# Moving two thirds of the W_qkv low-part split from the Vector engine to GpSimd, with one semaphore per part

A Trainium2 kernel in raw Bass, reviewed for correctness before it was run.

## The reference

~~~python
import numpy as np
import jax
import jax.numpy as jnp
def _softmax(x, axis=-1):
    return jax.nn.softmax(x, axis=axis)
def _gelu(x):
    return jax.nn.gelu(x, approximate=True)
def _silu(x):
    return jax.nn.silu(x)
def _sigmoid(x):
    return jax.nn.sigmoid(x)
def _layernorm(x, axis=-1, eps=1e-05):
    m = jnp.mean(x, axis=axis, keepdims=True)
    v = jnp.var(x, axis=axis, keepdims=True)
    return (x - m) / jnp.sqrt(v + eps)
def _scatter_add(tgt, idx, src, axis=0):
    return tgt.at[idx].add(src)
def _segment_sum(src, seg, n):
    return jax.ops.segment_sum(src, seg, n)
kernel_name = 'mk_cond_resid_d2_seqx_r4_178309'
def setup_inputs(seed: int=0):
    np.random.seed(seed)
    _w = jnp.asarray
    def _rec_inputs():
        import jax
        import jax.numpy as jnp
        _rk = jax.random.key(seed)
        x = 8.748e-05 + 1 * jax.random.normal(jax.random.fold_in(_rk, 1), (128, 64, 512), jnp.float32)
        _lenS = 64 - jax.random.randint(jax.random.fold_in(_rk, 7), (128,), 0, max(1, 64 // 4) + 1, jnp.int32)
        _lenS2 = 64 - jax.random.randint(jax.random.fold_in(_rk, 8), (128,), 0, max(1, 64 // 4) + 1, jnp.int32)
        cond_2048 = -9.80646e-05 + 1.00041 * jax.random.normal(jax.random.fold_in(_rk, 11), (128, 512), jnp.float32)
        return (x, cond_2048)
    x, cond_2048 = _rec_inputs()
    def _L0_cond_setup():
        import jax, jax.numpy as jnp
        import numpy as np
        DT = 0.01
        EPSILON = 0.08
        ALPHA = 0.7
        BETA = 0.8
        CLAMP = 20.0
        B, T, N = (64, 128, 512)
        def _derivative(q, p, drive, coupling, bias):
            i_couple = jnp.tanh(q) @ coupling.T
            dq = q - q ** 3 / 3.0 - p + drive + i_couple + bias
            dp = EPSILON * (q + ALPHA - BETA * p)
            return (dq, dp)
        def _rk4_step(q, p, drive, coupling, bias):
            dq1, dp1 = _derivative(q, p, drive, coupling, bias)
            dq2, dp2 = _derivative(q + 0.5 * DT * dq1, p + 0.5 * DT * dp1, drive, coupling, bias)
            dq3, dp3 = _derivative(q + 0.5 * DT * dq2, p + 0.5 * DT * dp2, drive, coupling, bias)
            dq4, dp4 = _derivative(q + DT * dq3, p + DT * dp3, drive, coupling, bias)
            q_next = q + DT / 6.0 * (dq1 + 2 * dq2 + 2 * dq3 + dq4)
            p_next = p + DT / 6.0 * (dp1 + 2 * dp2 + 2 * dp3 + dp4)
            q_next = jnp.clip(q_next, -CLAMP, CLAMP)
            p_next = jnp.clip(p_next, -CLAMP, CLAMP)
            return (q_next, p_next)
        key = jax.random.key(seed)
        k1, k2, k3, k4 = jax.random.split(key, 4)
        return {'q0': jax.random.normal(k1, (B, N), dtype=jnp.float32), 'p0': jax.random.normal(k2, (B, N), dtype=jnp.float32), 'input_drive_seq': jax.random.normal(k3, (B, T, N), dtype=jnp.float32), 'coupling': jax.random.normal(k4, (N, N), dtype=jnp.float32) * 0.01, 'bias': jnp.zeros((N,), dtype=jnp.float32)}
    _L0_cond_all = _L0_cond_setup()
    _L0_cond_in = {k: v for k, v in _L0_cond_all.items() if k in ('coupling', 'bias')}
    del _L0_cond_all
    def _L1_cond_setup():
        import jax, jax.numpy as jnp
        import numpy as np
        HEADS = 16
        EPS = 1e-06
        def _rms_norm(x, g):
            xf = x.astype(jnp.float32)
            y = xf * jax.lax.rsqrt(jnp.mean(xf * xf, axis=-1, keepdims=True) + EPS)
            return y.astype(x.dtype) * g
        key = jax.random.key(seed)
        ks = jax.random.split(key, 6)
        b, n, dim, emb_dim = (4, 512, 512, 512)
        d_head = dim // HEADS
        return {'x': jax.random.normal(ks[0], (b, n, dim), jnp.float32), 'emb': jax.random.normal(ks[1], (b, 1, emb_dim), jnp.float32), 'W_emb': jax.random.normal(ks[2], (emb_dim, 2 * dim), jnp.float32) * emb_dim ** (-0.5), 'b_emb': jnp.zeros((2 * dim,), jnp.float32), 'g_norm': jnp.ones((dim,), jnp.float32), 'W_qkv': jax.random.normal(ks[3], (dim, 3 * dim), jnp.float32) * dim ** (-0.5), 'g_q': jnp.ones((d_head,), jnp.float32), 'g_k': jnp.ones((d_head,), jnp.float32), 'W_out': jax.random.normal(ks[4], (dim, dim), jnp.float32) * dim ** (-0.5)}
    _L1_cond_all = _L1_cond_setup()
    _L1_cond_in = {k: v for k, v in _L1_cond_all.items() if k in ('W_emb', 'b_emb', 'g_norm', 'W_qkv', 'g_q', 'g_k', 'W_out')}
    del _L1_cond_all
    return {'x': x, 'cond_2048': cond_2048, 'L0_cond_coupling': _L0_cond_in['coupling'], 'L0_cond_bias': _L0_cond_in['bias'], 'L1_cond_W_emb': _L1_cond_in['W_emb'], 'L1_cond_b_emb': _L1_cond_in['b_emb'], 'L1_cond_g_norm': _L1_cond_in['g_norm'], 'L1_cond_W_qkv': _L1_cond_in['W_qkv'], 'L1_cond_g_q': _L1_cond_in['g_q'], 'L1_cond_g_k': _L1_cond_in['g_k'], 'L1_cond_W_out': _L1_cond_in['W_out']}
def reference(x, cond_2048, L0_cond_coupling, L0_cond_bias, L1_cond_W_emb, L1_cond_b_emb, L1_cond_g_norm, L1_cond_W_qkv, L1_cond_g_q, L1_cond_g_k, L1_cond_W_out):
    import jax
    import jax.numpy as jnp
    def _L0_cond_ref(q0, p0, input_drive_seq, coupling, bias):
        import jax, jax.numpy as jnp
        import numpy as np
        DT = 0.01
        EPSILON = 0.08
        ALPHA = 0.7
        BETA = 0.8
        CLAMP = 20.0
        B, T, N = (64, 128, 512)
        def _derivative(q, p, drive, coupling, bias):
            i_couple = jnp.tanh(q) @ coupling.T
            dq = q - q ** 3 / 3.0 - p + drive + i_couple + bias
            dp = EPSILON * (q + ALPHA - BETA * p)
            return (dq, dp)
        def _rk4_step(q, p, drive, coupling, bias):
            dq1, dp1 = _derivative(q, p, drive, coupling, bias)
            dq2, dp2 = _derivative(q + 0.5 * DT * dq1, p + 0.5 * DT * dp1, drive, coupling, bias)
            dq3, dp3 = _derivative(q + 0.5 * DT * dq2, p + 0.5 * DT * dp2, drive, coupling, bias)
            dq4, dp4 = _derivative(q + DT * dq3, p + DT * dp3, drive, coupling, bias)
            q_next = q + DT / 6.0 * (dq1 + 2 * dq2 + 2 * dq3 + dq4)
            p_next = p + DT / 6.0 * (dp1 + 2 * dp2 + 2 * dp3 + dp4)
            q_next = jnp.clip(q_next, -CLAMP, CLAMP)
            p_next = jnp.clip(p_next, -CLAMP, CLAMP)
            return (q_next, p_next)
        drive_tbn = jnp.swapaxes(input_drive_seq, 0, 1)
        def scan_fn(carry, drive):
            q, p = carry
            q, p = _rk4_step(q, p, drive, coupling, bias)
            return ((q, p), q)
        (_, _), q_trace_tbn = jax.lax.scan(scan_fn, (q0, p0), drive_tbn)
        return jnp.swapaxes(q_trace_tbn, 0, 1)
    def _L1_cond_ref(x, emb, W_emb, b_emb, g_norm, W_qkv, g_q, g_k, W_out):
        import jax, jax.numpy as jnp
        import numpy as np
        HEADS = 16
        EPS = 1e-06
        def _rms_norm(x, g):
            xf = x.astype(jnp.float32)
            y = xf * jax.lax.rsqrt(jnp.mean(xf * xf, axis=-1, keepdims=True) + EPS)
            return y.astype(x.dtype) * g
        b, n, dim = x.shape
        h = HEADS
        d = dim // h
        scale_shift = emb @ W_emb + b_emb
        scale, shift = jnp.split(scale_shift, 2, axis=-1)
        xn = _rms_norm(x, g_norm) * (1.0 + scale) + shift
        qkv = xn @ W_qkv
        qkv = qkv.reshape(b, n, 3, h, d)
        q, k, v = jnp.moveaxis(qkv, 2, 0)
        q = jnp.swapaxes(q, 1, 2)
        k = jnp.swapaxes(k, 1, 2)
        v = jnp.swapaxes(v, 1, 2)
        q = _rms_norm(q, g_q)
        k = _rms_norm(k, g_k)
        logits = jnp.einsum('bhqd,bhkd->bhqk', q, k) * d ** (-0.5)
        attn = jax.nn.softmax(logits, axis=-1)
        o = jnp.einsum('bhqk,bhkd->bhqd', attn, v)
        o = jnp.swapaxes(o, 1, 2).reshape(b, n, dim)
        return o + o @ W_out
    x = x + _L0_cond_ref(cond_2048, cond_2048, x, L0_cond_coupling, L0_cond_bias)
    x = x + _L1_cond_ref(x, cond_2048[:, None, :], L1_cond_W_emb, L1_cond_b_emb, L1_cond_g_norm, L1_cond_W_qkv, L1_cond_g_q, L1_cond_g_k, L1_cond_W_out)
    return x
_drawn_inputs = setup_inputs
def setup_inputs(seed=0):
    import zlib
    import numpy as np
    out = dict(_drawn_inputs(seed))
    spreads = {'L0_cond_bias': (0.0, 0.1),
     'L1_cond_b_emb': (0.0, 0.1),
     'L1_cond_g_norm': (1.0, 0.2),
     'L1_cond_g_q': (1.0, 0.6),
     'L1_cond_g_k': (1.0, 0.6)}
    factors = {}
    for name, (base, spread) in spreads.items():
        noise = np.random.default_rng([zlib.crc32(name.encode()), seed]).standard_normal(out[name].shape)
        drawn = base * np.exp(spread * noise) if base else spread * noise
        out[name] = jnp.asarray(drawn.astype(out[name].dtype))
    for name, factor in factors.items():
        out[name] = (out[name] * factor).astype(out[name].dtype)
    return out
~~~

## The kernel before

This version passed the check below.

Parts that the change does not touch are left out, as marked.

~~~python
from contextlib import ExitStack
import numpy as np
import concourse.bass as bass
from concourse import mybir
F32 = mybir.dt.float32
F32R = mybir.dt.float32r
I32 = mybir.dt.int32
ALU = mybir.AluOpType
ACT = mybir.ActivationFunctionType
AX = mybir.AxisListType
P = 128
DT, EPSILON, ALPHA, BETA, CLAMP = 0.01, 0.08, 0.7, 0.8, 20.0
HEADS, EPS = 16, 1e-6
STAGES = 4
P_SHIFT = ALPHA / BETA
def rk4_weights():
    q1, q2, q3, q4, p, drive = np.eye(6)
    half = 0.5 * DT
    def dp(q, p_stage):
        return EPSILON * (q - BETA * p_stage)
    p2 = p + half * dp(q1, p)
    p3 = p + half * dp(q2, p2)
# ... lines 23 to 32 left out
def fhn_attention_kernel(nc, x, cond, coupling, bias, w_emb, b_emb, g_norm, w_qkv, g_q, g_k, w_out, out):
    B, T, N = x.shape
    C = N // P
    D = N // HEADS
    HG = P // D
    G = HEADS // HG
    HP = HEADS // 2
    PAIRS = B * T // P
    assert B == P and 2 * T == P and C * P == N and G == C
    A_STEP, BASE, P_NEXT = rk4_weights()
    Q1, Q2, Q3, Q4, PP, DR = range(6)
    NEWTON_STEPS = 3
    ROOT_OPS = 4 + 3 * NEWTON_STEPS
    COMBOS = 11
    x1_scratch = nc.dram_tensor("x1_scratch", (B, T, N), F32, kind="Internal").ap()
    qk_scratch = nc.dram_tensor("qk_scratch", (B, T, 2 * N), F32, kind="Internal").ap()
    v_scratch = nc.dram_tensor("v_scratch", (B, 2, T, N), F32, kind="Internal").ap()
    with ExitStack() as ctx:
        def sb(name, shape, dt=F32):
            return ctx.enter_context(nc.sbuf_tensor(name, shape, dt))
        def sem(name):
            return ctx.enter_context(nc.semaphore(name))
        psum = ctx.enter_context(nc.psum_tensor("psum", [P, 8, 512], F32))
# ... lines 56 to 72 left out
        couple_lo = sb("couple_lo", [P, C, N], F32R)
        wqkv_hi = sb("wqkv_hi", [P, C, 3 * N], F32R)
        wqkv_lo = sb("wqkv_lo", [P, C, 3 * N], F32R)
        wout_hi = sb("wout_hi", [P, C, N], F32R)
        wout_lo = sb("wout_lo", [P, C, N], F32R)
# ... lines 78 to 93 left out
        sq_dump = condT[:, :, :].rearrange("p c n -> p (c n)")
        sumsq = sb("sumsq", [P, 1])
        sumsq_eps = sb("sumsq_eps", [P, 1])
        minus_half = sb("minus_half", [P, 1])
        eps_col = sb("eps_col", [P, 1])
        rms = sb("rms", [P, 1])
        xg = sb("xg", [P, N])
        xn = sb("xn", [P, N])
        xnT_hi = sb("xnT_hi", [P, C, P], F32R)
        xnT_lo = sb("xnT_lo", [P, C, P], F32R)
        head_sum = sb("head_sum", [P, 2 * HEADS])
        head_eps = sb("head_eps", [P, 2 * HEADS])
        head_half = sb("head_half", [P, 2 * HEADS])
        head_rms = sb("head_rms", [P, 2 * HEADS])
        head_tmp = sb("head_tmp", [P, 2 * HEADS])
        qk_row = sb("qk_row", [P, 2 * N])
        v_row = sb("v_row", [P, 2, N])
        staged = stage_w[:, :, :].rearrange("p c n -> p (c n)")
        staged_out = wout_f32[:, :, :].rearrange("p c n -> p (c n)")
        qk_in = [staged[:, 2 * k * N:2 * (k + 1) * N] for k in range(2)]
        v_in = [staged[:, (4 + 2 * k) * N:(6 + 2 * k) * N].rearrange("p (b n) -> p b n", b=2) for k in range(2)]
        qk_sq = v_row[:, :, :].rearrange("p e n -> p (e n)")
        qk_norm = qk_row
        KT_diag = staged[:, 8 * N:12 * N].rearrange("p (g b h k) -> p g b h k", g=G, b=2, h=HG)
        PT = base_all[:, 0:2 * N].rearrange("p (h n) -> p h n", h=HP)
        shifted = base_all[:, 2 * N:4 * N].rearrange("p (h k) -> p h k", h=HEADS)
        probs = staged_out[:, 0:2 * N].rearrange("p (h k) -> p h k", h=HEADS)
        y_row = [staged_out[:, (2 + k) * N:(3 + k) * N] for k in range(2)]
        x1_in = [sb(f"x1_in{k}", [P, N]) for k in range(2)]
        QT = sb("QT", [P, G, P])
        neg_max = sb("neg_max", [P, HEADS])
        row_sum = sb("row_sum", [P, HEADS])
        row_rcp = sb("row_rcp", [P, HEADS])
        resid = q[0:2]
        o_row, y_copy, oT_hi, oT_lo = xn, xg, xnT_hi, xnT_lo
        cond_in, couple_in, wqkv_in, wout_in, wemb_in, rows_in, gcols_in = (
            sem(n) for n in ("cond_in", "couple_in", "wqkv_in", "wout_in", "wemb_in", "rows_in", "gcols_in"))
        ident_zero, ident_ready, zeros_ready = sem("ident_zero"), sem("ident_ready"), sem("zeros_ready")
        coupT_ready, coup_hi_ready, coup_split = sem("coupT_ready"), sem("coup_hi_ready"), sem("coup_split")
        condT_done, condT_copied = sem("condT_done"), sem("condT_copied")
        emb_done, emb_read, emb_step = sem("emb_done"), sem("emb_read"), sem("emb_step")
        wqkv_hi_ready, wqkv_split = sem("wqkv_hi_ready"), sem("wqkv_split")
        wout_hi_ready, wout_split = sem("wout_hi_ready"), sem("wout_split")
        bias_ready, gqk_ready, gqk_step = sem("bias_ready"), sem("gqk_ready"), sem("gqk_step")
        q_ready, qT_ready, tanh_hi_ready, tanh_ready, tanh_lo_ready, coupled = (
            sem(n) for n in ("q_ready", "qT_ready", "tanh_hi_ready", "tanh_ready", "tanh_lo_ready", "coupled"))
        sq_ready, cube_ready, b_ready, combos = sem("sq_ready"), sem("cube_ready"), sem("b_ready"), sem("combos")
        drive_ready, drive_s_ready, p_s_ready, q1_s_ready = (
            sem(n) for n in ("drive_ready", "drive_s_ready", "p_s_ready", "q1_s_ready"))
        pd_ready, base_ready, qk_copied = sem("pd_ready"), sem("base_ready"), sem("qk_copied")
        x_loaded = [sem(f"x_loaded{k}") for k in range(2)]
        x1_ready, x1_stored, sumsq_ready, rms_ready, xg_ready, xn_ready, xnT_ready = (
            sem(n) for n in ("x1_ready", "x1_stored", "sumsq_ready", "rms_ready", "xg_ready", "xn_ready", "xnT_ready"))
        xnT_hi_ready, xnT_lo_ready, qkv_done = sem("xnT_hi_ready"), sem("xnT_lo_ready"), sem("qkv_done")
        half_ready, sumsq_eps_ready = sem("half_ready"), sem("sumsq_eps_ready")
        v_ready, qk_stored, v_stored = sem("v_ready"), sem("qk_stored"), sem("v_stored")
        qk_loaded, v_loaded, x1_loaded, y_stored = (
            [sem(f"{n}{k}") for k in range(2)] for n in ("qk_loaded", "v_loaded", "x1_loaded", "y_stored"))
        QKT_ready, QT_copied, KT_copied, S_ready, max_ready, shifted_ready, probs_ready = (
            sem(n) for n in ("QKT_ready", "QT_copied", "KT_copied", "S_ready", "max_ready", "shifted_ready", "probs_ready"))
        qk_sq_ready, qk_sum_ready, qk_root, qkn_ready = (
            sem(n) for n in ("qk_sq_ready", "qk_sum_ready", "qk_root", "qkn_ready"))
        sum_ready, rcp_ready, PT_ready, PT_copied, O_ready, o_ready, oT_ready = (
            sem(n) for n in ("sum_ready", "rcp_ready", "PT_ready", "PT_copied", "O_ready", "o_ready", "oT_ready"))
        oT_hi_ready, oT_lo_ready, Y_ready, Y_copied, resid_ready, y_ready = (
            sem(n) for n in ("oT_hi_ready", "oT_lo_ready", "Y_ready", "Y_copied", "resid_ready", "y_ready"))
        coupling_nat = stage_w[:, :, 0:N]
        wemb_nat = [wout_f32[:, :, :], qk_row[:, :].rearrange("p (c n) -> p c n", n=N), v_row[:, :, :]]
        wqkv_nat = stage_w[:, :, :]
        def rows(t):
            return bass.ds(t, 1)
        block = ctx.enter_context(nc.Block())
        @block.sync
        def _(sp):
            sp.dma_start(coupling_nat, coupling.rearrange("(c n) m -> n c m", c=C)).then_inc(couple_in, 16)
            sp.dma_start(q[1][:, :], cond).then_inc(cond_in, 16)
            sp.dma_start(x_in[0][:, :], x[:, 0, :]).then_inc(x_loaded[0], 16)
            sp.dma_start(x_in[1][:, :], x[:, 1, :]).then_inc(x_loaded[1], 16)
            sp.dma_start(bias_row[:, :], bias.partition_broadcast(P)).then_inc(rows_in, 16)
            sp.dma_start(gs_row[:, :], g_norm.partition_broadcast(P)).then_inc(rows_in, 16)
            sp.dma_start(emb_bias[:, :], b_emb.partition_broadcast(P)).then_inc(rows_in, 16)
            wemb_rows = w_emb.rearrange("(c p) n -> p c n", c=C)
            sp.dma_start(wemb_nat[0], wemb_rows[:, :, 0:N]).then_inc(wemb_in, 16)
# ... lines 177 to 181 left out
            sp.wait_ge(coupT_ready, C)
            sp.dma_start(wqkv_nat, w_qkv.rearrange("(c p) n -> p c n", c=C)).then_inc(wqkv_in, 16)
            sp.wait_ge(emb_done, 1)
            sp.dma_start(wout_f32[:, :, :], w_out.rearrange("(c p) n -> p c n", c=C)).then_inc(wout_in, 16)
# ... lines 186 to 243 left out
                    sp.wait_ge(O_ready, i)
                    sp.wait_ge(resid_ready, i)
                load_vx(i + 1, 1 - k)
                if store:
                    store_y(i - 2, k)
            steady(0, 0, first=True, store=False)
            steady(1, 1, store=False)
            with sp.Fori(1, PAIRS // 2 - 2) as m:
                for k in range(2):
                    steady(m * 2 + k, k)
            for i in range(PAIRS - 4, PAIRS - 1):
                steady(i, i % 2, qk=False)
            for i in range(PAIRS - 3, PAIRS):
                store_y(i, i % 2)
            for k in range(2):
                sp.wait_ge(y_stored[k], 16 * (PAIRS // 2))
        @block.tensor
        def _(pe):
            def couple(n):
                for c in range(C):
                    if c == 0:
                        pe.wait_ge(tanh_hi_ready, n + 1)
                    pe.matmul(ps_couple, tanh_hi[:, c * P:(c + 1) * P], couple_hi[:, c, :], start=(c == 0), stop=False)
                for c in range(C):
                    pe.matmul(ps_couple, tanh_hi[:, c * P:(c + 1) * P], couple_lo[:, c, :], start=False, stop=False)
                for c in range(C):
                    if c == 0:
                        pe.wait_ge(tanh_lo_ready, n + 1)
                    mm = pe.matmul(ps_couple, tanh_lo[:, c * P:(c + 1) * P], couple_hi[:, c, :], start=False, stop=(c == C - 1))
                mm.then_inc(coupled, 1)
            def transpose_q(src, ready, count):
                pe.wait_ge(ready, count)
                for c in range(C):
                    mm = pe.transpose(ps_qT[:, c * P:(c + 1) * P], src[:, c * P:(c + 1) * P], ident[:, :])
                mm.then_inc(qT_ready, 1)
            PRODUCTS = [(a, w, c) for a, w in ((xnT_hi, wqkv_hi), (xnT_hi, wqkv_lo), (xnT_lo, wqkv_hi)) for c in range(C)]
            def project(t, lo, hi):
                for j in range(lo, hi):
                    part, r = divmod(j, len(PRODUCTS))
                    a, w, c = PRODUCTS[r]
                    if isinstance(t, int) and t == 0 and r == 0:
                        pe.wait_ge(wqkv_split, part + 1)
                        if part < 2:
                            pe.wait_ge(emb_read, 2)
                    if j == 0:
                        pe.wait_ge(xnT_lo_ready, t + 1)
                        if not (isinstance(t, int) and t == 0):
                            pe.wait_ge(qk_copied, t)
                    if r == 0 and part == 2 and not (isinstance(t, int) and t == 0):
                        pe.wait_ge(v_ready, t)
                    mm = pe.matmul(ps_qkv[part], a[:, c, :], w[:, c, part * N:(part + 1) * N],
                                   start=(r == 0), stop=(r == len(PRODUCTS) - 1))
                    if r == len(PRODUCTS) - 1:
                        mm.then_inc(qkv_done, 1)
            def transpose_xn(t):
                pe.wait_ge(xn_ready, t + 1)
                for c in range(C):
                    mm = pe.transpose(ps_xnT[:, c * P:(c + 1) * P], xn[:, c * P:(c + 1) * P], ident[:, :])
                mm.then_inc(xnT_ready, 1)
            pe.wait_ge(ident_ready, 1)
            pe.wait_ge(couple_in, 16)
            for c in range(C):
                for g in range(C):
                    mm = pe.transpose(psum[:, c, g * P:(g + 1) * P], coupling_nat[:, g, c * P:(c + 1) * P], ident[:, :])
                mm.then_inc(coupT_ready, 1)
            pe.wait_ge(cond_in, 16)
            for c in range(C):
                mm = pe.transpose(psum[:, 4, c * P:(c + 1) * P], q[1][:, c * P:(c + 1) * P], ident[:, :])
            mm.then_inc(condT_done, 1)
            pe.wait_ge(coup_split, C)
            transpose_q(q[0], q_ready, 1)
            def embed(j):
                half, c = divmod(j, C)
                if j == 0:
                    pe.wait_ge(wemb_in, 48)
                    pe.wait_ge(condT_copied, 1)
                w = wemb_nat[0][:, c, :] if half == 0 else wemb_nat[1 + c // 2][:, c % 2, :]
                mm = pe.matmul(psum[:, 5 + half, :], condT[:, c, :], w,
                               start=(c == 0), stop=(c == C - 1))
                if c == C - 1:
                    mm.then_inc(emb_done, 1)
            BEFORE, AFTER = (5, 5, 5, 5), (5, 2, 5, 4)
            FIRST = (BEFORE[2] + AFTER[2] + BEFORE[3] + AFTER[3], 36 - BEFORE[1] - AFTER[1], 0, BEFORE[2] + AFTER[2])
# ... lines 327 to 442 left out
        def _(act):
# ... lines 444 to 500 left out
            act.wait_ge(coup_split, C)
            def step(t, last, fill_two, fill_one, two_first=False, first=False, between=None):
                n = t * STAGES
                tanh(n)
# ... lines 505 to 509 left out
                scale_q1(t, 2, 3)
                if between:
                    between(0)
                square_q(n + 1, q[1][:, :])
                tanh(n + 1)
                scale_q1(t, 3, 4)
                if between:
                    between(1)
                if fill_two:
                    copy_qk(t - 2, two_first)
                square_q(n + 2, q[2][:, :])
                tanh(n + 2)
                if fill_one:
                    split_xnT(t - 1)
                if between:
                    between(2)
                if fill_two:
                    copy_v(t - 2, two_first)
                square_q(n + 3, q[3][:, :])
                tanh(n + 3)
                if not last:
                    scale_p(t + 1, 0, 1)
                    scale_drive(t + 1)
                    scale_p(t + 1, 1, 3)
            def hi_wqkv(part):
                cols = slice(part * N, (part + 1) * N)
                act.wait_ge(wqkv_in, 16)
                act.activation(wqkv_hi[:, :, cols], wqkv_nat[:, :, cols], ACT.Copy).then_inc(wqkv_hi_ready, 1)
            step(0, False, False, False, first=True)
            step(1, False, False, True, between=hi_wqkv)
            step(2, False, True, True, two_first=True)
            step(3, False, True, True)
# ... lines 542 to 554 left out
            def copy_KT(i):
                act.wait_ge(QKT_ready, i + 1)
                for h in range(HG):
                    r = slice(h * D, (h + 1) * D)
                    o = act.activation(KT_diag[r, :, :, h, :], ps_KT[r, :].rearrange("p (g b k) -> p g b k", g=G, b=2), ACT.Copy)
                o.then_inc(KT_copied, 1)
# ... lines 561 to 567 left out
            def exp(i, first=False):
# ... lines 569 to 571 left out
                for half in range(2):
                    h = slice(half * HP, (half + 1) * HP)
                    act.wait_ge(shifted_ready, 2 * i + half + 1)
                    act.activation(probs[:, h, :], shifted[:, h, :], ACT.Exp).then_inc(probs_ready, 1)
# ... lines 576 to 622 left out
        def _(dve):
# ... lines 624 to 627 left out
            def tanh_split(n):
                dve.wait_ge(tanh_ready, n + 1)
                dve.tensor_tensor(tanh_lo[:, :], ps_tanh, tanh_hi[:, :].bitcast(F32), ALU.subtract).then_inc(tanh_lo_ready, 1)
            def b_of(n, s):
                dve.wait_ge(cube_ready, n + 1)
                stt(b_term[:, :], ps_cube, -A_STEP[s] / 3.0, base[s][:, :], ALU.mult, ALU.add).then_inc(b_ready, 1)
            def combine(dst, src, w, add):
                return stt(dst[:, :], src[:, :], w, add[:, :], ALU.mult, ALU.add)
            def next_q(n, s, dst, done):
                dve.wait_ge(b_ready, n + 1)
                dve.wait_ge(coupled, n + 1)
                stt(dst[:, :], ps_couple, A_STEP[s], b_term[:, :], ALU.mult, ALU.add).then_inc(done, 1)
            def norm_x(t):
                dve.wait_ge(rms_ready, t + 1)
                stt(xg[:, :], x1[:, :], rms[:, 0:1], gs_row[:, :], ALU.mult, ALU.mult).then_inc(xg_ready, 1)
            def split_xnT(t):
                dve.wait_ge(xnT_hi_ready, t + 1)
                flat = "p c n -> p (c n)"
                dve.tensor_tensor(xnT_lo[:, :, :].rearrange(flat), ps_xnT, xnT_hi[:, :, :].bitcast(F32).rearrange(flat),
                                  ALU.subtract).then_inc(xnT_lo_ready, 1)
            dve.wait_ge(cond_in, 16)
            dve.tensor_copy(q[0][:, :], q[1][:, :]).then_inc(q_ready, 1)
            dve.tensor_scalar(p_state[:, :], q[1][:, :], -P_SHIFT, None, ALU.add).then_inc(combos, 1)
            dve.wait_ge(rows_in, 48)
            dve.tensor_scalar(bias_row[:, :], bias_row[:, :], -P_SHIFT, None, ALU.add).then_inc(bias_ready, 1)
            for c in range(C):
                dve.wait_ge(coup_hi_ready, c + 1)
                dve.tensor_tensor(couple_lo[:, c, :], psum[:, c, :], couple_hi[:, c, :].bitcast(F32), ALU.subtract).then_inc(coup_split, 1)
            def scale_and_shift():
                dve.wait_ge(emb_done, 2)
                dve.tensor_tensor(shift_row[:, :], psum[:, 6, :], emb_bias[:, N:2 * N], ALU.add).then_inc(emb_read, 1)
                dve.tensor_tensor(emb_bias[:, 0:N], psum[:, 5, :], emb_bias[:, 0:N], ALU.add).then_inc(emb_read, 1)
                dve.wait_ge(emb_read, 2)
                stt(gs_row[:, :], emb_bias[:, 0:N], 1.0, gs_row[:, :], ALU.add, ALU.mult).then_inc(emb_step, 1)
                dve.wait_ge(emb_step, 1)
                dve.tensor_scalar(gs_row[:, :], gs_row[:, :], float(np.sqrt(N)), None, ALU.mult).then_inc(emb_step, 1)
                dve.wait_ge(emb_step, 2)
            def head_gains():
                dve.wait_ge(gcols_in, 16 * 2 * HG)
                dve.tensor_tensor(gqk_col[:, :], gq_col[:, :], gk_col[:, :], ALU.mult).then_inc(gqk_step, 1)
                dve.wait_ge(gqk_step, 1)
                dve.tensor_scalar(gqk_col[:, :], gqk_col[:, :], float(D) * float(D) ** -0.5, None, ALU.mult).then_inc(gqk_ready, 1)
            def lo_wqkv(part):
                cols = slice(part * N, (part + 1) * N)
                dve.wait_ge(wqkv_hi_ready, part + 1)
                dve.tensor_tensor(wqkv_lo[:, :, cols], wqkv_nat[:, :, cols], wqkv_hi[:, :, cols].bitcast(F32),
                                  ALU.subtract).then_inc(wqkv_split, 1)
            def step(t, fill_one, between=(None,) * STAGES):
                n = t * STAGES
                c0 = COMBOS * t + 1
                dve.wait_ge(combos, c0)
                dve.tensor_scalar(p_sum[:, :], p_state[:, :], P_NEXT[PP], None, ALU.mult).then_inc(combos, 1)
                dve.wait_ge(combos, c0 + 1)
                dve.wait_ge(q_ready, n + 1)
                combine(p_sum, q[0], P_NEXT[Q1], p_sum).then_inc(combos, 1)
                tanh_split(n)
                cube(n, q[0][:, :])
                dve.wait_ge(base_ready, 4 * t + 1)
                b_of(n, 0)
                if between[0]:
                    between[0]()
                next_q(n, 0, q[1], q_ready)
                dve.wait_ge(q_ready, n + 2)
                dve.wait_ge(combos, c0 + 2)
                combine(p_sum, q[1], P_NEXT[Q2], p_sum).then_inc(combos, 1)
                cube(n + 1, q[1][:, :])
                tanh_split(n + 1)
                dve.wait_ge(base_ready, 4 * t + 2)
                b_of(n + 1, 1)
                if fill_one:
                    norm_x(t - 1)
                dve.wait_ge(base_ready, 4 * t + 3)
                combine(base[2], q[1], BASE[2][Q2], base[2]).then_inc(combos, 1)
                if between[1]:
                    between[1]()
                next_q(n + 1, 1, q[2], q_ready)
                dve.wait_ge(combos, c0 + 3)
                dve.wait_ge(q_ready, n + 3)
                combine(p_sum, q[2], P_NEXT[Q3], p_sum).then_inc(combos, 1)
                cube(n + 2, q[2][:, :])
                tanh_split(n + 2)
                dve.wait_ge(combos, c0 + 4)
                b_of(n + 2, 2)
                if fill_one:
                    split_xnT(t - 1)
                dve.wait_ge(base_ready, 4 * t + 4)
                combine(base[3], q[1], BASE[3][Q2], base[3]).then_inc(combos, 1)
                if between[2]:
                    between[2]()
                next_q(n + 2, 2, q[3], q_ready)
                dve.wait_ge(q_ready, n + 4)
                dve.wait_ge(combos, c0 + 5)
                combine(p_sum, q[3], P_NEXT[Q4], p_sum).then_inc(combos, 1)
                cube(n + 3, q[3][:, :])
                dve.wait_ge(combos, c0 + 7)
                dve.wait_ge(p_s_ready, 4 * t + 4)
                dve.tensor_scalar(p_state[:, :], p_sum[:, :], CLAMP - P_SHIFT, -CLAMP - P_SHIFT, ALU.min, ALU.max).then_inc(combos, 1)
                dve.wait_ge(combos, c0 + 6)
                combine(base[3], q[2], BASE[3][Q3], base[3]).then_inc(combos, 1)
                tanh_split(n + 3)
                dve.wait_ge(combos, c0 + 9)
                combine(base[3], q[3], BASE[3][Q4], base[3]).then_inc(combos, 1)
                dve.wait_ge(combos, c0 + 10)
                b_of(n + 3, 3)
                if between[3]:
                    between[3]()
                next_q(n + 3, 3, qraw, combos)
                dve.wait_ge(combos, c0 + 11)
                if fill_one:
                    dve.wait_ge(x1_ready, t)
                dve.tensor_scalar(q[0][:, :], qraw[:, :], CLAMP, -CLAMP, ALU.min, ALU.max).then_inc(q_ready, 1)
            step(0, False, between=(head_gains, None, None, None))
            step(1, True, between=(scale_and_shift, lambda: lo_wqkv(0), lambda: lo_wqkv(1), lambda: lo_wqkv(2)))
            with dve.Fori(1, T // 2) as m:
                for k in range(2):
                    step(m * 2 + k, True)
            norm_x(T - 1)
            split_xnT(T - 1)
            dve.wait_ge(wout_hi_ready, 1)
            dve.tensor_tensor(wout_lo[:, :, :], wout_f32[:, :, :], wout_hi[:, :, :].bitcast(F32), ALU.subtract).then_inc(wout_split, 1)
            def sum_qk(i):
                dve.wait_ge(qk_sq_ready, i + 1)
                dve.tensor_reduce(head_sum[:, :], qk_sq.rearrange("p (h d) -> p h d", d=D), AX.X, ALU.add).then_inc(qk_sum_ready, 1)
            def head_root(i, lo=0, hi=ROOT_OPS):
                r0 = ROOT_OPS * i
                for j in range(lo, hi):
                    if j == 0:
                        dve.wait_ge(qk_sum_ready, i + 1)
                        o = dve.tensor_scalar(head_eps[:, :], head_sum[:, :], D * EPS, None, ALU.add)
                    elif j == 1:
                        o = dve.tensor_scalar(head_half[:, :], head_sum[:, :], D * EPS, -0.5, ALU.add, ALU.mult)
                    elif j == 2:
                        dve.wait_ge(qk_root, r0 + 1)
                        o = dve.tensor_scalar(head_tmp[:, :].bitcast(I32), head_eps[:, :].bitcast(I32), 1, None,
                                              ALU.logical_shift_right)
                    elif j == 3:
                        dve.wait_ge(qk_root, r0 + 3)
                        if not (isinstance(i, int) and i == 0):
                            dve.wait_ge(qkn_ready, i)
                        o = dve.tensor_scalar(head_rms[:, :].bitcast(I32), head_tmp[:, :].bitcast(I32), -1.0,
                                              float(0x5F3759DF), ALU.mult, ALU.add)
                    else:
                        dve.wait_ge(qk_root, r0 + j)
                        if j % 3 == 1:
                            o = dve.tensor_tensor(head_tmp[:, :], head_rms[:, :], head_rms[:, :], ALU.mult)
                        elif j % 3 == 2:
                            o = dve.tensor_tensor(head_tmp[:, :], head_tmp[:, :], head_half[:, :], ALU.mult)
                        else:
                            o = stt(head_rms[:, :], head_tmp[:, :], 1.5, head_rms[:, :], ALU.add, ALU.mult)
                    o.then_inc(qk_root, 1)
            S = ps_S.rearrange("p (h k) -> p h k", k=T)
            halves = [slice(half * HP, (half + 1) * HP) for half in range(2)]
            def row_max(i, half):
                h = halves[half]
# ... lines 782 to 802 left out
            def split_oT(i):
                dve.wait_ge(oT_hi_ready, i + 1)
                flat = "p c n -> p (c n)"
                dve.tensor_tensor(oT_lo[:, :, :].rearrange(flat), ps_O, oT_hi[:, :, :].bitcast(F32).rearrange(flat),
                                  ALU.subtract).then_inc(oT_lo_ready, 1)
            def pair(i, score=True, root=True, first=False):
                def small(lo, hi):
# ... lines 810 to 850 left out
        def _(pool):
# ... lines 852 to 860 left out
            def add_q1(t, s):
                if s == 0:
                    pool.wait_ge(q_ready, 4 * t + 1)
                    src = q[0]
                else:
                    pool.wait_ge(q1_s_ready, 3 * t + s)
                    src = q1_s[s - 1]
                pool.wait_ge(pd_ready, 4 * t + s + 1)
                add(base[s], base[s], src).then_inc(base_ready, 1)
            def make_drive(t, k, m, first=False):
                pool.wait_ge(x_loaded[k], 16 * m + 16)
                if not first:
                    pool.wait_ge(drive_s_ready, t)
                add(drive, x_in[k], bias_row).then_inc(drive_ready, 1)
            def make_x1(t, k, first=False):
                pool.wait_ge(q_ready, 4 * t + 5)
                if not first:
                    pool.wait_ge(x1_stored, 16 * t)
                add(x1, x_in[k], q[0]).then_inc(x1_ready, 1)
            def rms_x(t, first=False):
                pool.wait_ge(sumsq_ready, t + 1)
                if first:
                    pool.wait_ge(half_ready, 2)
                pool.tensor_tensor(sumsq_eps[:, :], sumsq[:, :], eps_col[:, :], ALU.add).then_inc(sumsq_eps_ready, 1)
                pool.wait_ge(sumsq_eps_ready, t + 1)
                pool.tensor_tensor(rms[:, :], sumsq_eps[:, :], minus_half[:, :], ALU.pow).then_inc(rms_ready, 1)
            def shift_x(t, first=False):
                pool.wait_ge(xg_ready, t + 1)
                if not first:
                    pool.wait_ge(xnT_ready, t)
                add(xn, xg, shift_row).then_inc(xn_ready, 1)
            pool.memset(ident[:, :], 0.0).then_inc(ident_zero, 1)
            pool.wait_ge(ident_zero, 1)
            pool.affine_select(out=ident[:, :], in_=ident[:, :], compare_op=ALU.not_equal, fill=1.0,
                               base=0, pattern=[[-1, P]], channel_multiplier=1).then_inc(ident_ready, 1)
            pool.memset(minus_half[:, :], -0.5).then_inc(half_ready, 1)
            pool.memset(eps_col[:, :], N * EPS).then_inc(half_ready, 1)
            pool.wait_ge(bias_ready, 1)
            make_drive(0, 0, 0, first=True)
            add_p(0, 0)
            add_p(0, 1)
            def step(t, k, m, last, fill_one, x_first=False):
                add_q1(t, 0)
                if fill_one:
                    make_x1(t - 1, 1 - k, x_first)
                add_q1(t, 1)
                if fill_one:
                    rms_x(t - 1, x_first)
                add_p(t, 2)
                add_q1(t, 2)
                if fill_one:
                    if x_first:
                        pool.wait_ge(emb_read, 2)
                    shift_x(t - 1, x_first)
                add_p(t, 3, first=not fill_one)
                add_q1(t, 3)
                if not last:
                    make_drive(t + 1, 1 - k, m + k)
                    add_p(t + 1, 0)
                    add_p(t + 1, 1)
            step(0, 0, 0, False, False)
            pool.wait_ge(emb_done, 2)
            pool.memset(v_row[:, :, :], 0.0).then_inc(zeros_ready, 1)
            step(1, 1, 0, False, True, x_first=True)
            with pool.Fori(1, T // 2 - 1) as m:
                for k in range(2):
                    step(m * 2 + k, k, m, False, True)
            step(T - 2, 0, T // 2 - 1, False, True)
            step(T - 1, 1, T // 2 - 1, True, True)
            make_x1(T - 1, 1)
            rms_x(T - 1)
            shift_x(T - 1)
            pool.wait_ge(wqkv_split, 3)
            pool.memset(KT_diag[:, :, :, :, :], 0.0).then_inc(zeros_ready, 1)
            def residual(i, k, m, fresh=False):
                pool.wait_ge(o_ready, i + 1)
                if not fresh:
                    pool.wait_ge(y_ready, i - 1)
                pool.wait_ge(x1_loaded[k], 16 * m + 16)
                add(resid[k], o_row, x1_in[k]).then_inc(resid_ready, 1)
            def add_y(i, k, m, fresh=False):
                pool.wait_ge(resid_ready, i + 1)
                pool.wait_ge(Y_copied, i + 1)
                if not fresh:
                    pool.wait_ge(y_stored[k], 16 * m)
                pool.tensor_tensor(y_row[k], resid[k][:, :], y_copy[:, :], ALU.add).then_inc(y_ready, 1)
            def norm_qk(i, k, first=False):
                pool.wait_ge(qk_root, ROOT_OPS * (i + 1))
                if not first:
                    pool.wait_ge(QKT_ready, i)
                pool.tensor_tensor(qk_norm[:, :].rearrange("p (h d) -> p h d", d=D), qk_in[k].rearrange("p (h d) -> p h d", d=D),
                                   head_rms[:, :].unsqueeze(2).to_broadcast([P, 2 * HEADS, D]), ALU.mult).then_inc(qkn_ready, 1)
            norm_qk(0, 0, first=True)
            norm_qk(1, 1)
            norm_qk(2, 0)
            def pair(i, k, m, fresh=False):
                residual(i, k, m, fresh=isinstance(i, int) and i == 1)
                norm_qk(i + 3, 1 - k)
                add_y(i - 1, 1 - k, m - 1 + k, fresh)
            residual(0, 0, 0, fresh=True)
            norm_qk(3, 1)
            pair(1, 1, 0, fresh=True)
            pair(2, 0, 1, fresh=True)
            pair(3, 1, 1)
            with pool.Fori(2, PAIRS // 2 - 2) as m:
                for k in range(2):
                    pair(m * 2 + k, k, m)
            pair(PAIRS - 4, 0, PAIRS // 2 - 2)
            for i in range(PAIRS - 3, PAIRS):
                residual(i, i % 2, i // 2)
                add_y(i - 1, (i - 1) % 2, (i - 1) // 2)
            add_y(PAIRS - 1, 1, PAIRS // 2 - 1)
_INS = ["x", "cond_2048", "L0_cond_coupling", "L0_cond_bias", "L1_cond_W_emb", "L1_cond_b_emb", "L1_cond_g_norm",
        "L1_cond_W_qkv", "L1_cond_g_q", "L1_cond_g_k", "L1_cond_W_out"]
def kernel(**inputs):
# ... lines 976 to 981 left out
    for name in _INS:
        a = _np.ascontiguousarray(inputs[name])
        arrays[f"in_{name}"] = a
        args.append(nc.dram_tensor(f"in_{name}", a.shape, _mybir.dt.from_np(a.dtype), kind="ExternalInput").ap())
    shape = inputs["x"].shape
    args.append(nc.dram_tensor("out_0", shape, _mybir.dt.float32, kind="ExternalOutput").ap())
# ... lines 988 to 991 left out
~~~

## The change

The projection weights are held as a high and a low float32r part, and the low part is a subtraction done during time step 1. The Vector engine carries the critical chain of that step, so it keeps only part 0 (the query columns), and GpSimd computes parts 1 and 2 at the end of its own step 1. Because two engines now produce the parts, `wqkv_split` becomes a list of three semaphores, one per part. The projection waits for the part it reads, and the `KT_diag` memset waits for all three before it clears the staging memory.

~~~diff
--- before.py
+++ after.py
@@ -131,9 +131,10 @@
         ident_zero, ident_ready, zeros_ready = sem("ident_zero"), sem("ident_ready"), sem("zeros_ready")
         coupT_ready, coup_hi_ready, coup_split = sem("coupT_ready"), sem("coup_hi_ready"), sem("coup_split")
         condT_done, condT_copied = sem("condT_done"), sem("condT_copied")
         emb_done, emb_read, emb_step = sem("emb_done"), sem("emb_read"), sem("emb_step")
-        wqkv_hi_ready, wqkv_split = sem("wqkv_hi_ready"), sem("wqkv_split")
+        wqkv_hi_ready = sem("wqkv_hi_ready")
+        wqkv_split = [sem(f"wqkv_split{part}") for part in range(3)]
         wout_hi_ready, wout_split = sem("wout_hi_ready"), sem("wout_split")
         bias_ready, gqk_ready, gqk_step = sem("bias_ready"), sem("gqk_ready"), sem("gqk_step")
         q_ready, qT_ready, tanh_hi_ready, tanh_ready, tanh_lo_ready, coupled = (
             sem(n) for n in ("q_ready", "qT_ready", "tanh_hi_ready", "tanh_ready", "tanh_lo_ready", "coupled"))
@@ -281,9 +282,9 @@
                 for j in range(lo, hi):
                     part, r = divmod(j, len(PRODUCTS))
                     a, w, c = PRODUCTS[r]
                     if isinstance(t, int) and t == 0 and r == 0:
-                        pe.wait_ge(wqkv_split, part + 1)
+                        pe.wait_ge(wqkv_split[part], 1)
                         if part < 2:
                             pe.wait_ge(emb_read, 2)
                     if j == 0:
                         pe.wait_ge(xnT_lo_ready, t + 1)
@@ -666,13 +667,12 @@
                 dve.wait_ge(gcols_in, 16 * 2 * HG)
                 dve.tensor_tensor(gqk_col[:, :], gq_col[:, :], gk_col[:, :], ALU.mult).then_inc(gqk_step, 1)
                 dve.wait_ge(gqk_step, 1)
                 dve.tensor_scalar(gqk_col[:, :], gqk_col[:, :], float(D) * float(D) ** -0.5, None, ALU.mult).then_inc(gqk_ready, 1)
-            def lo_wqkv(part):
-                cols = slice(part * N, (part + 1) * N)
-                dve.wait_ge(wqkv_hi_ready, part + 1)
-                dve.tensor_tensor(wqkv_lo[:, :, cols], wqkv_nat[:, :, cols], wqkv_hi[:, :, cols].bitcast(F32),
-                                  ALU.subtract).then_inc(wqkv_split, 1)
+            def lo_wqkv():
+                dve.wait_ge(wqkv_hi_ready, 1)
+                dve.tensor_tensor(wqkv_lo[:, :, 0:N], wqkv_nat[:, :, 0:N], wqkv_hi[:, :, 0:N].bitcast(F32),
+                                  ALU.subtract).then_inc(wqkv_split[0], 1)
             def step(t, fill_one, between=(None,) * STAGES):
                 n = t * STAGES
                 c0 = COMBOS * t + 1
                 dve.wait_ge(combos, c0)
@@ -736,9 +736,9 @@
                 if fill_one:
                     dve.wait_ge(x1_ready, t)
                 dve.tensor_scalar(q[0][:, :], qraw[:, :], CLAMP, -CLAMP, ALU.min, ALU.max).then_inc(q_ready, 1)
             step(0, False, between=(head_gains, None, None, None))
-            step(1, True, between=(scale_and_shift, lambda: lo_wqkv(0), lambda: lo_wqkv(1), lambda: lo_wqkv(2)))
+            step(1, True, between=(scale_and_shift, lo_wqkv, None, None))
             with dve.Fori(1, T // 2) as m:
                 for k in range(2):
                     step(m * 2 + k, True)
             norm_x(T - 1)
@@ -898,8 +898,13 @@
             pool.wait_ge(bias_ready, 1)
             make_drive(0, 0, 0, first=True)
             add_p(0, 0)
             add_p(0, 1)
+            def lo_wqkv(part):
+                cols = slice(part * N, (part + 1) * N)
+                pool.wait_ge(wqkv_hi_ready, part + 1)
+                pool.tensor_tensor(wqkv_lo[:, :, cols], wqkv_nat[:, :, cols], wqkv_hi[:, :, cols].bitcast(F32),
+                                   ALU.subtract).then_inc(wqkv_split[part], 1)
             def step(t, k, m, last, fill_one, x_first=False):
                 add_q1(t, 0)
                 if fill_one:
                     make_x1(t - 1, 1 - k, x_first)
@@ -915,8 +920,11 @@
                 add_p(t, 3, first=not fill_one)
                 add_q1(t, 3)
                 if not last:
                     make_drive(t + 1, 1 - k, m + k)
+                if x_first:
+                    lo_wqkv(1)
+                    lo_wqkv(2)
                     add_p(t + 1, 0)
                     add_p(t + 1, 1)
             step(0, 0, 0, False, False)
             pool.wait_ge(emb_done, 2)
@@ -929,9 +937,10 @@
             step(T - 1, 1, T // 2 - 1, True, True)
             make_x1(T - 1, 1)
             rms_x(T - 1)
             shift_x(T - 1)
-            pool.wait_ge(wqkv_split, 3)
+            for part in range(3):
+                pool.wait_ge(wqkv_split[part], 1)
             pool.memset(KT_diag[:, :, :, :, :], 0.0).then_inc(zeros_ready, 1)
             def residual(i, k, m, fresh=False):
                 pool.wait_ge(o_ready, i + 1)
                 if not fresh:
~~~

## The check

The check is the build for the chip, then a run in the instruction-level simulator with its race detector on. The run must end, and the outputs must be finite and agree with the reference within bounds. The ways it can end:

A. it passes
B. a data race: two accesses to the same memory (SBUF, PSUM or DRAM) that nothing orders, a PSUM bank conflict among them
C. a semaphore race: a wait that different increments can meet, or an increment or clear that is not ordered with a wait and can change what the wait sees
D. deadlock or hang: instructions wait on each other for ever, whether the build finds the cycle, the simulator stops, or the run times out
E. NaN or inf turns up in an output or on the way
F. wrong values: finite, but they differ from the reference by more than the check allows
G. a read of memory that was never written or still holds another tile's data, or an access out of bounds
H. the build refuses the kernel: no space, an operand or instruction that the hardware rules do not allow, or a check of the builder such as low-precision accumulation
I. the chip stops the program with an error

## The review, before the run

**The new subtraction.** GpSimd's `lo_wqkv(part)` waits on `wqkv_hi_ready >= part + 1`. The ScalarE helper `hi_wqkv` raises that semaphore once per part, in order, after `act.wait_ge(wqkv_in, 16)`. The operands `wqkv_nat`, `wqkv_hi` and `wqkv_lo` are all in SBUF, so the rule that GpSimd cannot touch PSUM is respected. The shapes are `[P, C, N]` on all three operands, and the high part is read through `bitcast(F32)`, as before. The numerics are the same subtraction.

**The split semaphores.** Each `wqkv_split[part]` gets one increment: part 0 from VectorE, parts 1 and 2 from GpSimd. The projection waits `pe.wait_ge(wqkv_split[part], 1)`. No wait can be met by another part's increment, which a single counter fed by two engines would have allowed. The `KT_diag` memset overlays columns of `stage_w`, and it now waits on all three. Safe.

**VectorE.** `step(1, True, between=(scale_and_shift, lo_wqkv, None, None))` calls the zero-argument helper once. The `if between[i]` guards skip the `None` entries. Safe.

**GpSimd's step tail: the place that deserves the least trust.** After the change it reads:

`if not last:` / `make_drive(t + 1, 1 - k, m + k)` / `if x_first:` / `lo_wqkv(1)` / `lo_wqkv(2)` / `add_p(t + 1, 0)` / `add_p(t + 1, 1)`.

The new `if x_first:` stands at the indentation of `if not last:`. The two unchanged `add_p` lines keep their deeper indentation, so they now belong to the `x_first` block. Only `step(1, 1, 0, False, True, x_first=True)` sets that flag. Every other step but the last loses its `add_p(t + 1, 0)` and `add_p(t + 1, 1)`.

The body of `add_p` is not shown, but its role can be inferred. `add_q1` does `pool.wait_ge(pd_ready, 4 * t + s + 1)` before adding into `base[s]`, which is a budget of four increments per time step. There are four `add_p` calls per step, for s = 0 to 3. The increments of `pd_ready` are:

- Prologue: `add_p(0, 0)` and `add_p(0, 1)` bring it to 2.
- Step 0: `add_q1(0, 0)` needs 1 and `add_q1(0, 1)` needs 2. `add_p(0, 2)` gives 3 and `add_q1(0, 2)` needs 3. `add_p(0, 3)` gives 4 and `add_q1(0, 3)` needs 4. All are met.
- Tail of step 0: `x_first` is false, so `add_p(1, 0)` and `add_p(1, 1)` are not issued. The count stays at 4.
- Step 1 begins with `add_q1(1, 0)`, which waits for `pd_ready >= 5`.

The next increment would come from `add_p(1, 2)`, later in the same GpSimd stream and behind this wait. GpSimd therefore blocks on itself for ever.

The others follow. `base_ready` stops at 4, and VectorE in step 1 needs `dve.wait_ge(base_ready, 4 * t + 1)`, which is 5. `q_ready` then stops at 5. TensorE and ScalarE wait for the stage-1 state. The parts `lo_wqkv(1)` and `lo_wqkv(2)` are never reached.

**Could something else fail earlier?** Dropping increments only lowers counts, so no consumer is released early. Before the stall GpSimd runs only its prologue, step 0, `make_drive(1, ...)` and the `v_row` memset behind `emb_done`. Those keep their waits, so no new race shows up first. Wrong values would require the run to finish. A refusal of the float32r output on GpSimd is possible but unlikely.

Chances: A 2%, B 2%, C 1%, D 91%, E 0.5%, F 1%, G 0.5%, H 1.5%, I 0.5%.

Forecast: D

## The result

The version deadlocked.

~~~text
DeadlockException: Deadlock detected!
simulate(): machine quiescent with 54 timeline(s) still parked — deadlock:
  core 0 I-1823: parked on DeviceAcquire { device: Engine { engine: Activation, component: WAIT_STAGE }, role: OTHER, parts: DeviceParts { mask: 65535, mode: 0 } }
  core 0 I-1823: parked on SemWait { wait: SyncWait { sync_type: semaphore, id: 146, ant_name: Some("x1_ready"), wait_mode: sem_ge_imm, wait_value: Some(1), wait_reg: None }, receive_overhead_ns: 8 }
  core 0 I-1824: parked on DeviceAcquire { device: Engine { engine: Activation, component: WAIT_STAGE }, role: OTHER, parts: DeviceParts { mask: 65535, mode: 0 } }
  core 0 I-1826: parked on DeviceAcquire { device: Engine { engine: Activation, component: WAIT_STAGE }, role: OTHER, parts: DeviceParts { mask: 65535, mode: 0 } }
  core 0 I-1828: parked on DeviceAcquire { device: Engine { engine: Activation, component: WAIT_STAGE }, role: OTHER, parts: DeviceParts { mask: 65535, mode: 0 } }
  core 0 I-1830: parked on DeviceAcquire { device: Engine { engine: Activation, component: WAIT_STAGE }, role: OTHER, parts: DeviceParts { mask: 65535, mode: 0 } }
  core 0 I-1831: parked on DeviceAcquire { device: Engine { engine: Activation, component: WAIT_STAGE }, role: OTHER, parts: DeviceParts { mask: 65535, mode: 0 } }
  core 0 I-1832: parked on DeviceAcquire { device: Engine { engine: Activation, component: WAIT_STAGE }, role: OTHER, parts: DeviceParts { mask: 65535, mode: 0 } }
  core 0 I-1834: parked on DeviceAcquire { device: Engine { engine: Activation, component: WAIT_STAGE }, role: OTHER, parts: DeviceParts { mask: 65535, mode: 0 } }
  core 0 I-1841: parked on DeviceAcquire { device: Engine { engine: Activation, component: ISSUE_QUEUE }, role: OTHER, parts: DeviceParts { mask: 65535, mode: 0 } }
  core 0 I-2519: parked on SemWait { wait: SyncWait { sync_type: semaphore, id: 142, ant_name: Some("base_ready"), wait_mode: sem_ge_imm, wait_value: Some(5), wait_reg: None }, receive_overhead_ns: 11 }
  core 0 I-3387: parked on SemWait { wait: SyncWait { sync_type: semaphore, id: 141, ant_name: Some("pd_ready"), wait_mode: sem_ge_imm, wait_value: Some(5), wait_reg: None }, receive_overhead_ns: 35 }
  core 0 I-3389: parked on DeviceAcquire { device: Engine { engine: Pool, component: WAIT_STAGE }, role: OTHER, parts: DeviceParts { mask: 65535, mode: 0 } }
  core 0 I-3391: parked on DeviceAcquire { device: Engine { engine: Pool, component: WAIT_STAGE }, role: OTHER, parts: DeviceParts { mask: 65535, mode: 0 } 
~~~

## The repair

A later version passed the same check. Against the failing version:

~~~diff
--- before.py
+++ after.py
@@ -915,21 +915,21 @@
                 add_q1(t, 2)
                 if fill_one:
                     if x_first:
                         pool.wait_ge(emb_read, 2)
                     shift_x(t - 1, x_first)
                 add_p(t, 3, first=not fill_one)
                 add_q1(t, 3)
                 if not last:
                     make_drive(t + 1, 1 - k, m + k)
-                if x_first:
-                    lo_wqkv(1)
-                    lo_wqkv(2)
+                    if x_first:
+                        lo_wqkv(1)
+                        lo_wqkv(2)
                     add_p(t + 1, 0)
                     add_p(t + 1, 1)
             step(0, 0, 0, False, False)
             pool.wait_ge(emb_done, 2)
             pool.memset(v_row[:, :, :], 0.0).then_inc(zeros_ready, 1)
             step(1, 1, 0, False, True, x_first=True)
             with pool.Fori(1, T // 2 - 1) as m:
                 for k in range(2):
                     step(m * 2 + k, k, m, False, True)
~~~

## Why

**The fault.** It is one indentation level in GpSimd's `step`:

`if not last:` / `make_drive(t + 1, 1 - k, m + k)` / `if x_first:` / `lo_wqkv(1)` / `lo_wqkv(2)` / `add_p(t + 1, 0)` / `add_p(t + 1, 1)`

The new `if x_first:` stands level with `if not last:`. The two old `add_p` lines are unchanged in the diff, but their condition is now `x_first` instead of `not last`. Only `step(1, 1, 0, False, True, x_first=True)` sets that flag, so every other step that issued them before stops issuing them (the last step never did).

**The count.** The body of `add_p` is left out, but `add_q1` waits with `pool.wait_ge(pd_ready, 4 * t + s + 1)`. That fits one `pd_ready` increment per `add_p`, four per time step.

- The prologue's `add_p(0, 0)` and `add_p(0, 1)` give 2.
- Step 0's `add_p(0, 2)` and `add_p(0, 3)` give 4, and its four `add_q1` waits (1 to 4) are met.
- Step 0's tail should then issue `add_p(1, 0)` and `add_p(1, 1)`. Here `x_first` is false, so neither exists.
- Step 1 opens with `add_q1(1, 0)`, which needs `pd_ready >= 5`.

In code order the waiter, `add_q1(1, 0)`, is the first call of step 1. The next instruction that could raise the semaphore, `add_p(1, 2)`, comes later in the same step on the same engine. GpSimd thus waits for an increment that stands behind its own wait.

**The message.** Each of its three semaphore lines follows from this:

- I-3387 is parked on `pd_ready` with value 5. With t = 1 and s = 0 that is the wait of `add_q1(1, 0)`. The Pool lines after it are waiting to acquire Pool's wait stage.
- I-2519 is parked on `base_ready` with value 5. This is VectorE's `dve.wait_ge(base_ready, 4 * t + 1)` at t = 1. The fifth increment belongs to the blocked `add_q1(1, 0)`.
- I-1823 is parked on `x1_ready` with value 1. In GpSimd's step 1, `make_x1(t - 1, 1 - k, x_first)` follows `add_q1(t, 0)`, so it was never reached. ScalarE's own wait is in left-out lines.

The other printed lines only say that an engine's wait stage or issue queue is occupied.

**The repair.** It indents `if x_first:` and its two calls by one level, inside `if not last:`. The `add_p` lines are textually untouched and fall back under `not last`. Step 0 again issues `add_p(1, 0)` and `add_p(1, 1)`, which brings `pd_ready` to 6 before step 1 needs 5 and 6. Every step but the last feeds its successor. This cures the cause: the missing producers exist again, and no wait was weakened. Step 1 still runs `lo_wqkv(1)` and `lo_wqkv(2)` before `add_p(2, 0)`, the same order as in the failing text.

**What has nothing to do with it.** The repair leaves everything else in the change alone, and that version passed. This covers the three `wqkv_split` semaphores, the projection's `pe.wait_ge(wqkv_split[part], 1)`, VectorE's shortened `lo_wqkv`, the loop of waits before the `KT_diag` memset, and the subtraction into a float32r tile on GpSimd.

**Not settled.** Against a count of 54 parked timelines only 14 lines are printed (13 instructions, I-1823 twice), and none of those names TensorE or SP. Their exact stopping points are not shown. Whether moving the subtractions saves time is not run.

## On a chip

The fault would hang a chip too: the `pd_ready` increments of `add_p(1, 0)` and `add_p(1, 1)` are absent from GpSimd's program and the next one stands behind the wait, so no timing can satisfy it. The Trainium skill, "Debugging Trainium Hangs", lists an unsatisfiable set of semaphore waits among the causes of a kernel hang, which would end at the execution timeout. This rests on the code and that page; a chip run is not run.

## The review in hindsight

The review forecast the right letter for the right cause. The deciding step was reading the two unchanged lines in their new context: "they now belong to the `x_first` block". It then counted `pd_ready` to 4 and named the wait for 5 in `add_q1(1, 0)`, which is the value the tool prints. It also predicted VectorE's wait for `base_ready` at 5, and that is printed as well.

One detail was loose. "TensorE and ScalarE wait for the stage-1 state" was asserted without a traced wait. The tool shows ScalarE parked on `x1_ready` at 1. The producer of that value is visible: `make_x1(t - 1, 1 - k, x_first)` stands right after `add_q1(t, 0)` in GpSimd's step, hence behind the blocked wait. ScalarE's side is in left-out lines, so the exact wait could not be read, but `x1_ready` could have been listed among the counters that freeze. This does not touch the conclusion.

## What to carry to other kernels

When a change inserts an `if` in front of existing lines, re-read the unchanged lines after it: a diff shows them as context although their condition may be new. If those lines raise a counting semaphore, recount increments against waits for every call of the enclosing function, above all for calls where the new condition is false. A wait that is not yet met, and whose missing increments all stand later in the same engine's instruction stream, can never be met.
